# Routing matmuls moved to float32r operands, with new rounded copies, a two-part weight list and SBUF space taken back for them

A Trainium2 kernel in raw Bass, reviewed for correctness before it was run.

## The reference

~~~python
import numpy as np
import jax
import jax.numpy as jnp
def _softmax(x, axis=-1):
    return jax.nn.softmax(x, axis=axis)
def _gelu(x):
    return jax.nn.gelu(x, approximate=True)
def _silu(x):
    return jax.nn.silu(x)
def _sigmoid(x):
    return jax.nn.sigmoid(x)
def _layernorm(x, axis=-1, eps=1e-05):
    m = jnp.mean(x, axis=axis, keepdims=True)
    v = jnp.var(x, axis=axis, keepdims=True)
    return (x - m) / jnp.sqrt(v + eps)
def _scatter_add(tgt, idx, src, axis=0):
    return tgt.at[idx].add(src)
def _segment_sum(src, seg, n):
    return jax.ops.segment_sum(src, seg, n)
kernel_name = 'mk_cond_resid_d2_seqx_r8_5a7c06'
def setup_inputs(seed: int=0):
    np.random.seed(seed)
    _w = jnp.asarray
    def _rec_inputs():
        import jax
        import jax.numpy as jnp
        _rk = jax.random.key(seed)
        x = -0.0002071 + 1 * jax.random.normal(jax.random.fold_in(_rk, 1), (16, 128, 128), jnp.float32)
        _lenS = 128 - jax.random.randint(jax.random.fold_in(_rk, 7), (16,), 0, max(1, 128 // 4) + 1, jnp.int32)
        _lenS2 = 128 - jax.random.randint(jax.random.fold_in(_rk, 8), (16,), 0, max(1, 128 // 4) + 1, jnp.int32)
        cond_8 = jax.random.uniform(jax.random.fold_in(_rk, 11), (16, 8), jnp.float32, 0.0, 0.983423)
        return (x, cond_8)
    x, cond_8 = _rec_inputs()
    def _L0_cond_setup():
        import jax, jax.numpy as jnp
        import numpy as np
        R = 16
        ALPHA = 32.0
        SCALING = ALPHA / R
        key = jax.random.key(seed)
        ks = jax.random.split(key, 6)
        B, T, C, O, E = (16, 1500, 128, 128, 8)
        x = jax.random.normal(ks[0], (B, T, C), dtype=jnp.float32)
        w = jax.random.uniform(ks[1], (B, E), dtype=jnp.float32)
        W_base = jax.random.normal(ks[2], (O, C), dtype=jnp.float32) * 0.02
        b_base = jax.random.normal(ks[3], (O,), dtype=jnp.float32) * 0.02
        As = jax.random.normal(ks[4], (E, R, C), dtype=jnp.float32) * 0.02
        Bs = jax.random.normal(ks[5], (E, O, R), dtype=jnp.float32) * 0.02
        return {'x': x, 'w': w, 'W_base': W_base, 'b_base': b_base, 'As': As, 'Bs': Bs}
    _L0_cond_all = _L0_cond_setup()
    _L0_cond_in = {k: v for k, v in _L0_cond_all.items() if k in ('W_base', 'b_base', 'As', 'Bs')}
    del _L0_cond_all
    def _L1_cond_setup():
        import jax, jax.numpy as jnp
        import numpy as np
        TOP_K = 2
        NUM_MOE_LAYERS = 12
        def _gemma_mlp(x, gate_w, up_w, down_w):
            g = jnp.einsum('bsh,hi->bsi', x, gate_w)
            u = jnp.einsum('bsh,hi->bsi', x, up_w)
            return jnp.einsum('bsi,ih->bsh', jax.nn.gelu(g, approximate=True) * u, down_w)
        key = jax.random.key(seed)
        ks = jax.random.split(key, 8)
        B, S, H, I, E = (32, 32, 128, 512, 8)
        std = 0.02
        return {'x': jax.random.normal(ks[0], (B, S, H), jnp.float32), 'router_logits': jax.random.normal(ks[1], (B, E), jnp.float32), 'skill_gate': jax.random.normal(ks[2], (E, H, I), jnp.float32) * std, 'skill_up': jax.random.normal(ks[3], (E, H, I), jnp.float32) * std, 'skill_down': jax.random.normal(ks[4], (E, I, H), jnp.float32) * std, 'shared_gate': jax.random.normal(ks[5], (H, I), jnp.float32) * std, 'shared_up': jax.random.normal(ks[6], (H, I), jnp.float32) * std, 'shared_down': jax.random.normal(ks[7], (I, H), jnp.float32) * std}
    _L1_cond_all = _L1_cond_setup()
    _L1_cond_in = {k: v for k, v in _L1_cond_all.items() if k in ('skill_gate', 'skill_up', 'skill_down', 'shared_gate', 'shared_up', 'shared_down')}
    del _L1_cond_all
    return {'x': x, 'cond_8': cond_8, 'L0_cond_W_base': _L0_cond_in['W_base'], 'L0_cond_b_base': _L0_cond_in['b_base'], 'L0_cond_As': _L0_cond_in['As'], 'L0_cond_Bs': _L0_cond_in['Bs'], 'L1_cond_skill_gate': _L1_cond_in['skill_gate'], 'L1_cond_skill_up': _L1_cond_in['skill_up'], 'L1_cond_skill_down': _L1_cond_in['skill_down'], 'L1_cond_shared_gate': _L1_cond_in['shared_gate'], 'L1_cond_shared_up': _L1_cond_in['shared_up'], 'L1_cond_shared_down': _L1_cond_in['shared_down']}
def reference(x, cond_8, L0_cond_W_base, L0_cond_b_base, L0_cond_As, L0_cond_Bs, L1_cond_skill_gate, L1_cond_skill_up, L1_cond_skill_down, L1_cond_shared_gate, L1_cond_shared_up, L1_cond_shared_down):
    import jax
    import jax.numpy as jnp
    def _L0_cond_ref(x, w, W_base, b_base, As, Bs):
        import jax, jax.numpy as jnp
        import numpy as np
        R = 16
        ALPHA = 32.0
        SCALING = ALPHA / R
        out = jnp.einsum('btc,oc->bto', x, W_base) + b_base
        h = jnp.einsum('btc,erc->bter', x, As)
        lora = jnp.einsum('bter,eor,be->bto', h, Bs, w)
        return out + lora * SCALING
    def _L1_cond_ref(x, router_logits, skill_gate, skill_up, skill_down, shared_gate, shared_up, shared_down):
        import jax, jax.numpy as jnp
        import numpy as np
        TOP_K = 2
        NUM_MOE_LAYERS = 12
        def _gemma_mlp(x, gate_w, up_w, down_w):
            g = jnp.einsum('bsh,hi->bsi', x, gate_w)
            u = jnp.einsum('bsh,hi->bsi', x, up_w)
            return jnp.einsum('bsi,ih->bsh', jax.nn.gelu(g, approximate=True) * u, down_w)
        B = x.shape[0]
        E = skill_gate.shape[0]
        rw = jax.nn.softmax(router_logits.astype(jnp.float32), axis=-1)
        w, sel = jax.lax.top_k(rw, TOP_K)
        w = w / w.sum(axis=-1, keepdims=True)
        w = w.astype(x.dtype)
        scale = 1.0 / NUM_MOE_LAYERS
        w = scale * w + (1.0 - scale) * jax.lax.stop_gradient(w)
        dense_w = jnp.zeros((B, E), x.dtype).at[jnp.arange(B)[:, None], sel].add(w)
        def step(acc, params):
            g, u, d, we = params
            return (acc + we[:, None, None] * _gemma_mlp(x, g, u, d), None)
        out, _ = jax.lax.scan(step, jnp.zeros_like(x), (skill_gate, skill_up, skill_down, dense_w.T))
        out = out + _gemma_mlp(x, shared_gate, shared_up, shared_down)
        return out
    x = x + _L0_cond_ref(x, cond_8, L0_cond_W_base, L0_cond_b_base, L0_cond_As, L0_cond_Bs)
    x = x + _L1_cond_ref(x, cond_8, L1_cond_skill_gate, L1_cond_skill_up, L1_cond_skill_down, L1_cond_shared_gate, L1_cond_shared_up, L1_cond_shared_down)
    return x
_drawn_inputs = setup_inputs
def setup_inputs(seed=0):
    import zlib
    import numpy as np
    out = dict(_drawn_inputs(seed))
    spreads = {}
    factors = {'L0_cond_b_base': 2.833,
     'L1_cond_skill_gate': 6.454,
     'L1_cond_skill_up': 6.373,
     'L1_cond_skill_down': 6.376,
     'L1_cond_shared_gate': 4.61,
     'L1_cond_shared_up': 4.525,
     'L1_cond_shared_down': 4.518}
    for name, (base, spread) in spreads.items():
        noise = np.random.default_rng([zlib.crc32(name.encode()), seed]).standard_normal(out[name].shape)
        drawn = base * np.exp(spread * noise) if base else spread * noise
        out[name] = jnp.asarray(drawn.astype(out[name].dtype))
    for name, factor in factors.items():
        out[name] = (out[name] * factor).astype(out[name].dtype)
    return out
~~~

## The kernel before

This version passed the check below.

Parts that the change does not touch are left out, as marked.

~~~python
from contextlib import ExitStack
import concourse.bass as bass
from concourse import mybir
F32 = mybir.dt.float32
F32R = mybir.dt.float32r
U32 = mybir.dt.uint32
I32 = mybir.dt.int32
ALU = mybir.AluOpType
ACT = mybir.ActivationFunctionType
AXIS_X = mybir.AxisListType.X
LORA_SCALING = 2.0
GRAD_SCALE = 1.0 / 12.0
def lora_then_top2_moe(nc, x, cond, W_base, b_base, As, Bs, ex_gate, ex_up, ex_down,
                       sh_gate, sh_up, sh_down, out):
    B, S, H = x.shape
    E, _, I = ex_gate.shape
    R = As.shape[1]
    P = 128
    assert S == P and H == P and E * R == P and I == 512
    GB = I // S
    NG = B // GB
    NC = I // P
    WARM_UP = 5
    DN = NC * H
    GU = 4 * I
    G_HI, U_HI = 0, 2 * I
    NU = NG * NC
    NP = 12
    NF, NL = 4, 4
    NS = NF + NL
    PB = NU + NF
    LB = PB + 2 * NP
    LEFT = 2 * NP
    NBUF = 3
    RT_WEIGHTS = 11
    with ExitStack() as ctx:
        def sb(name, shape, dt=F32):
            return ctx.enter_context(nc.sbuf_tensor(name, shape, dt))
        def sem(name):
            return ctx.enter_context(nc.semaphore(name))
        cond_sb = sb("cond_sb", [B, E])
        a_sb = sb("a_sb", [P, H])
        b_nat = sb("b_nat", [H, E, R])
        w_nat = sb("w_nat", [H, H])
        bias = sb("bias", [H, 1])
        ident = sb("ident", [P, P])
        ones = sb("ones", [B, P])
        zeros = sb("zeros", [P, P])
        bT = sb("bT", [P, H])
        wT = sb("wT", [H, H])
        cond_er = sb("cond_er", [B, E, R])
        lora_s = sb("lora_s", [P, B])
        top8 = sb("top8", [B, 8])
        top_idx = sb("top_idx", [B, 8], U32)
        top_idxf = sb("top_idxf", [B, 4])
        rt = sb("rt", [B, 32])
        iota = sb("iota", [B, 32])
        thr = sb("thr", [B, 8])
        bcol = sb("bcol", [B, 1])
        ltri = sb("ltri", [B, B])
        upick = sb("upick", [B, 3, 8])
        memb = sb("memb", [B, 2, B])
        memb_sum = sb("memb_sum", [B, B])
        rank_n = sb("rank_n", [B, 2, B])
        n_ge = sb("n_ge", [B, B, 8])
        half = sb("half", [B, B])
        par = sb("par", [B, B])
        starts = sb("starts", [B, 3, 8])
        pos_e = sb("pos_e", [B, 4, 8])
        pos_ke = sb("pos_ke", [B, 2, 8])
        pos = sb("pos", [B, 2])
        single = sb("single", [B, 2])
        twice = sb("twice", [B, 4])
        left_rank = sb("left_rank", [B, 4])
        lp = sb("lp", [B, 16])
        rows = sb("rows", [B, 2, 3, 32])
        wlist = sb("wlist", [P, 32])
        idx = sb("idx", [1, 64], I32)
        two_b = sb("two_b", [1, 17], I32)
        slot_eb = sb("slot_eb", [1, NP], I32)
        six_b = sb("six_b", [1, 4], I32)
        four_b = sb("four_b", [1, 2], I32)
        two_e = sb("two_e", [1, 4], I32)
        four_e = sb("four_e", [1, 2], I32)
        xn = sb("xn", [P, B, H])
        xT = sb("xT", [P, B, S])
        work = sb("work", [P, 4, I])
        x1s = sb("x1s", [P, B, 2, S], F32R)
# ... lines 89 to 93 left out
        wexd = sb("wexd", [P, E * DN])
        hT_hi = sb("hT_hi", [P, 2, I], F32R)
        with nc.sbuf_tensor("sB", [P, NG, GB, H], F32) as sB:
            pass
        hT_lo = sb("hT_lo", [P, 2, I], F32R)
        xs = sb("xs", [P, NBUF, S])
        wstd = sb("wstd", [P, NBUF, 2, DN], F32R)
        with nc.sbuf_tensor("raw_ex", [P, E, 2, I], F32) as raw_ex:
            pass
        wst = sb("wst", [P, NBUF, GU], F32R)
        xp = sb("xp", [P, NBUF, 2, 2, S], F32R)
        ob = sb("ob", [P, 4, H])
        raw_sh = sst[:, NBUF - 1, :].rearrange("p (k n) -> p k n", k=2)
        def f32(ap):
            return ap.bitcast(F32)
        bank = [ctx.enter_context(nc.psum_tensor(f"bank{i}", [P, I], F32)) for i in range(8)]
        gate_ps = [bank[0], bank[1]]
        up_ps = [bank[2], bank[3], bank[4]]
        shared_ps = bank[5]
        slot_ps = [bank[5], bank[6], bank[7]]
        single_ps = [bank[6], bank[7], bank[6], bank[7], bank[7], bank[5], bank[7], bank[6]]
        merge_ps = [bank[5], bank[6]]
        count_ps = bank[3]
        start_ps = bank[6]
        rank_ps = bank[7]
        list_ps = bank[6]
        ld_small = [sem(f"ld_{n}") for n in ("cond", "a", "b", "w", "bias")]
        ld_cond, ld_a, ld_b, ld_w, ld_bias = ld_small
# ... lines 122 to 127 left out
        zeros_ready = sem("zeros_ready")
        consts = sem("consts")
        const_fill = sem("const_fill")
        rt_step = sem("rt_step")
# ... lines 132 to 186 left out
        def x1_lo(g):
            return x1s[:, bass.ds(g * GB, GB), 1, :]
        SINGLES = list(range(NU, PB)) + list(range(LB, LB + NL))
        def split_count(t):
            return t + (1 - NF)
        def down_at(eng, n):
            return eng.snap(eng.value_load(idx[0:1, bass.ds(n, 1)], min_val=0, max_val=E - 1) * DN)
        def batch_at(eng, n):
            return eng.value_load(idx[0:1, bass.ds(n + 32, 1)], min_val=0, max_val=B - 1)
        def read(eng, table, n, top):
            return eng.value_load(table[0:1, bass.ds(n, 1)], min_val=0, max_val=top - 1)
        P_PAD, P_TWO_B, P_SLOT_EB, P_TWO_E, P_FOUR_E, P_FOUR_B, P_SIX_PART, P_SIX_B = range(1, 9)
        S_MEMB, S_PAR, S_POS, S_CLASS, S_ROWS = 3, 5, 11, 16, 32
        block = ctx.enter_context(nc.Block())
        @block.sync
        def _(sp):
            sp.dma_start(b_nat[:, :, :], Bs.rearrange("e o r -> o e r")).then_inc(ld_b, 16)
            sp.dma_start(xn[:, 0:GB, :], x[0:GB].rearrange("b s h -> s b h")).then_inc(ld_x[0], 16)
            sp.dma_start(w_nat[:, :], W_base).then_inc(ld_w, 16)
            def load_x(g):
                sp.dma_start(xn[:, g * GB:(g + 1) * GB, :],
                             x[g * GB:(g + 1) * GB].rearrange("b s h -> s b h")).then_inc(ld_x[g], 16)
            load_x(1)
            sp.dma_start(raw_sh[:, 0, :], sh_gate).then_inc(ld_sh_gate, 16)
            load_x(2)
# ... lines 212 to 259 left out
            for i in range(NL):
                sp.wait_ge(res_done, i + 1)
                sp.dma_start(out[bass.ds(last[i], 1)].rearrange("b s h -> s (b h)"), ob[:, i, :]).then_inc(st_out, 16)
            sp.wait_ge(st_out, 16 * (NG + NL))
        @block.gpsimd
        def _(pool):
            pool.memset(ident[:, :], 0.0).then_inc(const_fill, 1)
            pool.memset(ones[:, :], 1.0).then_inc(const_fill, 1)
            pool.memset(upick[:, :, :], 2.0).then_inc(const_fill, 1)
            pool.memset(ltri[:, :], 1.0).then_inc(const_fill, 1)
            pool.wait_ge(const_fill, 1)
            pool.affine_select(out=ident[:, :], in_=ident[:, :], compare_op=ALU.not_equal, fill=1.0,
                               base=0, pattern=[[-1, P]], channel_multiplier=1).then_inc(consts, 1)
            pool.iota(iota[:, :], pattern=[[1, 32]], base=0, channel_multiplier=0,
                      allow_small_or_imprecise_dtypes=True).then_inc(consts, 1)
            pool.wait_ge(const_fill, 4)
            pool.affine_select(out=ltri[:, :], in_=ltri[:, :], compare_op=ALU.is_gt, fill=0.0,
                               base=0, pattern=[[1, B]], channel_multiplier=-1).then_inc(consts, 1)
            pool.affine_select(out=upick[:, 0, :], in_=upick[:, 0, :], compare_op=ALU.is_gt, fill=0.0,
                               base=0, pattern=[[1, 8]], channel_multiplier=-1).then_inc(consts, 1)
            pool.affine_select(out=upick[:, 1, :], in_=upick[:, 1, :], compare_op=ALU.is_gt, fill=0.0,
                               base=0, pattern=[[-1, 8]], channel_multiplier=1).then_inc(consts, 1)
            pool.affine_select(out=upick[:, 2, :], in_=upick[:, 2, :], compare_op=ALU.is_equal, fill=0.0,
                               base=0, pattern=[[-1, 8]], channel_multiplier=1).then_inc(consts, 1)
            pool.iota(thr[:, :], pattern=[[2, 8]], base=2, channel_multiplier=0,
                      allow_small_or_imprecise_dtypes=True).then_inc(consts, 1)
            pool.iota(bcol[:, :], pattern=[[0, 1]], base=0, channel_multiplier=1,
                      allow_small_or_imprecise_dtypes=True).then_inc(consts, 1)
            pool.wait_ge(consts, 8)
            pool.wait_ge(rt_step, 4)
            for k in range(2):
                pool.tensor_scalar(memb[:, k, :], iota[:, 0:B], top_idxf[:, k:k + 1], None, ALU.is_equal
                                   ).then_inc(sort_step, 1)
            pool.wait_ge(sort_step, 2)
            pool.tensor_tensor(memb_sum[:, :], memb[:, 0, :], memb[:, 1, :], ALU.add).then_inc(sort_step, 1)
            pool.wait_ge(setup_sb, 2)
            for g in range(2, NG):
                pool.tensor_tensor(sB[:, g, :, :],
                                   bT[:, :].rearrange("p (a o) -> p a o", a=1).to_broadcast([P, GB, H]),
                                   lora_s[:, g * GB:(g + 1) * GB].rearrange("p (b a) -> p b a", a=1)
                                   .to_broadcast([P, GB, H]), ALU.mult).then_inc(sB_later, 1)
            pool.wait_ge(sh_hi, 1)
            pool.tensor_tensor(wsh[:, I:2 * I], raw_sh[:, 0, :], f32(wsh[:, 0:I]), ALU.subtract).then_inc(sh_glo, 1)
            pool.wait_ge(ld_sh_down, 16)
            pool.tensor_copy(wshd[:, 0, :, :], raw_shd[:, :, :]).then_inc(sh_dhi, 1)
            pool.wait_ge(sh_dhi, 1)
            pool.tensor_tensor(wshd[:, 1, :, :], raw_shd[:, :, :], f32(wshd[:, 0, :, :]), ALU.subtract).then_inc(sh_dlo, 1)
            def x1_whole(g):
                pool.wait_ge(x1lo_ready, g + 1)
                pool.tensor_tensor(total[:, g * GB:(g + 1) * GB, :], f32(x1_hi(g)), f32(x1_lo(g)), ALU.add
                                   ).then_inc(x1_ready, 1)
            def up_lo(e, after):
                pool.wait_ge(ex_hi, 2 * e + 2)
                pool.wait_ge(ex_glo, after)
                pool.tensor_tensor(wex[:, e * GU + U_HI + I:(e + 1) * GU], raw_ex[:, e, 1, :],
                                   f32(wex[:, e * GU + U_HI:e * GU + U_HI + I]), ALU.subtract).then_inc(ex_ulo, 1)
            x1_whole(0)
            pool.wait_ge(x1_ps, NG)
            pool.memset(base[:, :, :], 0.0).then_inc(base_zero, 1)
            pool.wait_ge(sort_sum, 2)
            pool.tensor_scalar(par[:, :], half[:, :], -2.0, None, ALU.mult).then_inc(sort_step, 1)
            pool.wait_ge(sort_step, 4)
            pool.tensor_tensor(par[:, :], par[:, :], rank_n[:, 1, :], ALU.add).then_inc(sort_step, 1)
            pool.wait_ge(sort_sb, 2)
            pool.tensor_tensor(pos_e[:, 0, :], rank_n[:, 0, 0:8], starts[:, 2, :], ALU.subtract).then_inc(sort_step, 1)
            pool.tensor_tensor(pos_e[:, 1, :], rank_n[:, 0, 0:8], starts[:, 0, :], ALU.add).then_inc(sort_step, 1)
            pool.wait_ge(sort_step, 6)
            pool.tensor_scalar(pos_e[:, 0, :], pos_e[:, 0, :], 0.0, None, ALU.is_equal).then_inc(sort_step, 1)
            pool.wait_ge(sort_step, 8)
            pool.tensor_tensor(pos_e[:, 2, :], pos_e[:, 0, :], starts[:, 1, :], ALU.mult).then_inc(sort_step, 1)
            pool.wait_ge(sort_step, 9)
            pool.tensor_tensor(pos_e[:, 3, :], pos_e[:, 1, :], pos_e[:, 2, :], ALU.add).then_inc(sort_step, 1)
            pool.wait_ge(sort_step, 10)
            pool.tensor_tensor(pos_ke[:, :, :], memb[:, :, 0:8],
                               pos_e[:, 3, :].rearrange("p (a e) -> p a e", a=1).to_broadcast([B, 2, 8]),
                               ALU.mult).then_inc(sort_step, 1)
            pool.wait_ge(sort_sum, 3)
            pool.tensor_scalar(single[:, :], pos[:, :], float(LEFT), None, ALU.is_ge).then_inc(sort_step, 1)
            pool.wait_ge(sort_step, 12)
            pool.tensor_tensor(twice[:, 0:1], single[:, 0:1], single[:, 1:2], ALU.mult).then_inc(sort_step, 1)
            pool.tensor_tensor(twice[:, 2:3], single[:, 0:1], single[:, 1:2], ALU.add).then_inc(sort_step, 1)
            pool.wait_ge(sort_step, 14)
            pool.tensor_scalar(twice[:, 3:4], twice[:, 0:1], -2.0, None, ALU.mult).then_inc(sort_step, 1)
            pool.wait_ge(sort_step, 15)
            pool.tensor_tensor(twice[:, 1:2], twice[:, 2:3], twice[:, 3:4], ALU.add).then_inc(sort_step, 1)
            x1_whole(1)
            up_lo(0, 1)
            up_lo(1, 2)
            pool.wait_ge(sort_sb, 3)
            pool.tensor_tensor(lp[:, 0:1], left_rank[:, 1:2], left_rank[:, 2:3], ALU.add).then_inc(sort_step, 1)
            pool.tensor_tensor(lp[:, 1:2], left_rank[:, 0:1], left_rank[:, 2:3], ALU.subtract).then_inc(sort_step, 1)
            pool.wait_ge(sort_step, 18)
            pool.tensor_tensor(lp[:, 2:3], left_rank[:, 0:1], lp[:, 0:1], ALU.subtract).then_inc(sort_step, 1)
            pool.tensor_scalar(lp[:, 4:5], lp[:, 1:2], lp[:, 0:1], 8.0, ALU.subtract, ALU.add).then_inc(sort_step, 1)
            pool.tensor_scalar(lp[:, 5:6], lp[:, 0:1], float(LEFT), None, ALU.add).then_inc(sort_step, 1)
            pool.wait_ge(sort_step, 21)
            pool.tensor_copy(lp[:, 3:4], lp[:, 4:5]).then_inc(sort_step, 1)
            pool.wait_ge(sort_step, 22)
            pool.tensor_scalar(lp[:, 6:8], lp[:, 2:4], twice[:, 0:1], lp[:, 5:6], ALU.mult, ALU.add).then_inc(sort_step, 1)
            pool.wait_ge(sort_step, 23)
            pool.tensor_tensor(lp[:, 8:10], lp[:, 6:8], pos[:, :], ALU.subtract).then_inc(sort_step, 1)
            pool.wait_ge(sort_step, 24)
            pool.tensor_tensor(lp[:, 10:12], lp[:, 8:10], single[:, :], ALU.mult).then_inc(sort_step, 1)
            pool.wait_ge(sort_step, 25)
            pool.tensor_tensor(lp[:, 12:14], lp[:, 10:12], pos[:, :], ALU.add).then_inc(sort_step, 1)
            pool.wait_ge(sort_step, 26)
            pool.wait_ge(rt_step, RT_WEIGHTS)
            for k in range(2):
                for i, value in enumerate((top_idxf[:, k:k + 1], bcol[:, 0:1], rt[:, 22 + k:23 + k])):
                    pool.tensor_scalar(rows[:, k, i, :], iota[:, :], lp[:, 12 + k:13 + k], value,
                                       ALU.is_equal, ALU.mult).then_inc(sort_step, 1)
            x1_whole(2)
            up_lo(2, 4)
            up_lo(3, 5)
            x1_whole(3)
            up_lo(4, 5)
            def stage_single(s):
                if s >= NBUF:
                    pool.wait_ge(up_done, SINGLES[s - NBUF] + 1)
                b = batch_at(pool, LEFT + s)
                pool.tensor_tensor(xs[:, s % NBUF, :], f32(x1s[:, bass.ds(b, 1), 0, :]).rearrange("p a s -> p (a s)"),
                                   f32(x1s[:, bass.ds(b, 1), 1, :]).rearrange("p a s -> p (a s)"), ALU.add
                                   ).then_inc(xs_ready, 1)
            def stage_slot(p, j):
                both = read(pool, slot_eb, p, E * B * B)
                for n, b in enumerate(((both // B) % B, both % B)):
                    pool.tensor_copy(xp[:, j, :, n, :],
                                     f32(x1s[:, bass.ds(b, 1), :, :]).rearrange("p a v s -> p (a v) s")
                                     ).then_inc(xp_ready, 1)
            def down_lo(p, j):
                e0 = pool.snap(read(pool, slot_eb, p, E * B * B) // (B * B) * DN)
                pool.wait_ge(wd_hi_done, p + 1)
                pool.tensor_tensor(wstd[:, j, 1, :], wexd[:, bass.ds(e0, DN)], f32(wstd[:, j, 0, :]),
                                   ALU.subtract).then_inc(wd_lo_done, 1)
            pool.wait_ge(lists_ready, 2)
            pool.wait_ge(x1lo_ready, NG)
# ... lines 396 to 418 left out
        def _(act):
# ... lines 420 to 423 left out
            act.activation(rt[:, 8:16], top8[:, :], ACT.Exp, bias=rt[:, 0:1],
                           accum_out=rt[:, 1:2]).then_inc(exp_done, 1)
            def copy_xT(g):
                act.wait_ge(xT_ps, g + 1)
                act.copy(xT[:, g * GB:(g + 1) * GB, :], bank[4 + g][:, :].rearrange("p (b s) -> p b s", b=GB)
                         ).then_inc(xT_ready, 1)
            def split_x1_hi(g):
                act.wait_ge(x1_ps, g + 1)
                act.activation(x1_hi(g), bank[4 + g][:, :].rearrange("p (b s) -> p b s", b=GB), ACT.Identity,
                               bias=bias[:, 0:1]).then_inc(x1hi_ready, 1)
            act.wait_ge(sort_mm, 1)
            act.copy(rank_n[:, :, :], count_ps[0:B, 0:2 * B].rearrange("p (a b) -> p a b", a=2)).then_inc(sort_sb, 1)
            copy_xT(0)
            act.wait_ge(exp_done, 1)
            act.activation(rt[:, 24:25], rt[:, 8:9], ACT.Gelu_apprx_tanh).then_inc(gelu_table, 1)
            copy_xT(1)
            act.wait_ge(ld_sh_gate, 16)
# ... lines 441 to 465 left out
            def shared_group(g):
                for c in range(NC):
# ... lines 468 to 473 left out
                    if g == 0 and c == 2:
                        act.wait_ge(sort_mm, 2)
                        act.copy(starts[:, :, :], start_ps[0:B, 0:24].rearrange("p (a b) -> p a b", a=3)
                                 ).then_inc(sort_sb, 1)
# ... lines 478 to 481 left out
                    if g == 1 and c == 2:
                        act.wait_ge(sort_mm, 3)
                        act.copy(left_rank[:, :], rank_ps[0:B, 0:4]).then_inc(sort_sb, 1)
                    if g == 3 and c == 0:
                        act.wait_ge(sort_mm, 4)
                        act.copy(wlist[:, :], list_ps[:, 64:96]).then_inc(lists_ready, 1)
            def down_hi(p, j, e0):
                if not (isinstance(p, int) and p < NBUF):
# ... lines 490 to 519 left out
        def _(dve):
            dve.memset(zeros[:, :], 0.0).then_inc(zeros_ready, 1)
            dve.wait_ge(ld_cond, 16)
            dve.tensor_scalar(cond_er[:, :, :], cond_sb[:, :].rearrange("b (e a) -> b e a", a=1).to_broadcast([B, E, R]),
                              LORA_SCALING, None, ALU.mult).then_inc(cond_er_ready, 1)
            dve.max(top8[:, :], cond_sb[:, :]).then_inc(rt_step, 1)
            dve.wait_ge(rt_step, 1)
            dve.max_index(top_idx[:, :], top8[:, :], cond_sb[:, :]).then_inc(rt_step, 1)
            dve.tensor_scalar(rt[:, 0:1], top8[:, 0:1], -1.0, None, ALU.mult).then_inc(rt_step, 1)
            dve.wait_ge(rt_step, 2)
            dve.tensor_copy(top_idxf[:, 0:2], top_idx[:, 0:2]).then_inc(rt_step, 1)
            def router_weights():
                dve.wait_ge(exp_done, 1)
                dve.reciprocal(rt[:, 2:3], rt[:, 1:2]).then_inc(rt_step, 1)
                dve.wait_ge(rt_step, 5)
                dve.tensor_scalar(rt[:, 16:18], rt[:, 8:10], rt[:, 2:3], None, ALU.mult).then_inc(rt_step, 1)
            def router_sum():
                dve.wait_ge(rt_step, 6)
                dve.tensor_tensor(rt[:, 3:4], rt[:, 16:17], rt[:, 17:18], ALU.add).then_inc(rt_step, 1)
                dve.wait_ge(rt_step, 7)
                dve.reciprocal(rt[:, 4:5], rt[:, 3:4]).then_inc(rt_step, 1)
                dve.wait_ge(rt_step, 8)
                dve.tensor_scalar(rt[:, 18:20], rt[:, 16:18], rt[:, 4:5], None, ALU.mult).then_inc(rt_step, 1)
                dve.wait_ge(rt_step, 9)
                dve.tensor_scalar(rt[:, 20:22], rt[:, 18:20], GRAD_SCALE, None, ALU.mult).then_inc(rt_step, 1)
                dve.wait_ge(rt_step, 10)
                dve.scalar_tensor_tensor(rt[:, 22:24], rt[:, 18:20], 1.0 - GRAD_SCALE, rt[:, 20:22],
                                         ALU.mult, ALU.add).then_inc(rt_step, 1)
            def scale_B(g, bT=bT):
                dve.tensor_tensor(sB[:, g, :, :],
                                  bT[:, :].rearrange("p (a o) -> p a o", a=1).to_broadcast([P, GB, H]),
                                  lora_s[:, g * GB:(g + 1) * GB].rearrange("p (b a) -> p b a", a=1)
                                  .to_broadcast([P, GB, H]), ALU.mult).then_inc(sB_ready, 1)
            def w_eff(g):
                dve.wait_ge(delta_ps, g + 1)
                dve.tensor_tensor(work[:, g, :].rearrange("p (b o) -> p b o", b=GB),
                                  bank[g][:, :].rearrange("p (b o) -> p b o", b=GB),
                                  wT[:, :].rearrange("p (a o) -> p a o", a=1).to_broadcast([P, GB, H]),
                                  ALU.add).then_inc(weff_ready, 1)
            def split_x1_lo(g):
                dve.wait_ge(x1hi_ready, g + 1)
                dve.scalar_tensor_tensor(x1_lo(g), bank[4 + g][:, :].rearrange("p (b s) -> p b s", b=GB), bias[:, 0:1],
                                         f32(x1_hi(g)), ALU.add, ALU.subtract).then_inc(x1lo_ready, 1)
            dve.wait_ge(setup_ps, 1)
            dve.tensor_copy(lora_s[:, :], bank[5][:, 0:B]).then_inc(setup_sb, 1)
# ... lines 565 to 571 left out
            dve.wait_ge(setup_ps, 3)
            dve.wait_ge(consts, 1)
            dve.tensor_tensor(wT[:, :], bank[6][:, 0:H], ident[:, :], ALU.add).then_inc(setup_sb, 1)
            dve.wait_ge(setup_sb, 3)
            w_eff(0)
# ... lines 577 to 580 left out
            dve.tensor_tensor(wsh[:, 3 * I:4 * I], raw_sh[:, 1, :], f32(wsh[:, 2 * I:3 * I]),
                              ALU.subtract).then_inc(sh_lo, 1)
            dve.wait_ge(ld_bias, 16)
            split_x1_lo(0)
# ... lines 585 to 587 left out
            def gated(t, q, u):
                dve.wait_ge(up_done, t + 1)
                dve.wait_ge(gelu_done, t + 1)
                dve.tensor_tensor(up_ps[u][:, :], up_ps[u][:, :], gelu_sb[q], ALU.mult).then_inc(h_done, 1)
            def gated_single(s):
                t = SINGLES[s]
                dve.wait_ge(up_done, t + 1)
                dve.wait_ge(gelu_done, t + 1)
                if s >= 2:
                    dve.wait_ge(down_done, SINGLES[s - 2] + 1)
                dve.tensor_tensor(h_sb[t % 2], up_ps[t % 3][:, :], gelu_sb[t % 2], ALU.mult).then_inc(h_done, 1)
            def split_h_lo(t, q, u, count):
                dve.wait_ge(hi_done, count)
                if isinstance(t, int) and PB <= t < PB + 2:
                    dve.wait_ge(down_done, NU)
                elif not (isinstance(t, int) and t < 2):
                    dve.wait_ge(down_done, t - 1)
                dve.tensor_tensor(hT_lo[:, q, :], up_ps[u][:, :], f32(hT_hi[:, q, :]), ALU.subtract).then_inc(lo_done, 1)
            def gate_lo(e):
                dve.wait_ge(ex_hi, 2 * e + 1)
                dve.tensor_tensor(wex[:, e * GU + I:e * GU + 2 * I], raw_ex[:, e, 0, :],
                                  f32(wex[:, e * GU:e * GU + I]), ALU.subtract).then_inc(ex_glo, 1)
            def sum_group(g):
                dve.wait_ge(down_done, NC * g + NC)
# ... lines 612 to 615 left out
            def pack(out, high, places, low):
                dve.scalar_tensor_tensor(out, high, float(places), low, ALU.mult, ALU.add).then_inc(packs, 1)
            def shared_group(g):
                for c in range(NC):
# ... lines 620 to 626 left out
                        sum_group(g - 1)
                    if g > 0 and c >= 2:
                        gate_lo(2 * g - 1 + c - 2)
                    if g == 0 and c == 0:
                        dve.wait_ge(consts, 8)
                        dve.wait_ge(sort_sb, 1)
                        dve.tensor_tensor(n_ge[:, :, :],
                                          rank_n[:, 1, :].rearrange("p (b a) -> p b a", a=1).to_broadcast([B, B, 8]),
                                          thr[:, :].rearrange("p (a r) -> p a r", a=1).to_broadcast([B, B, 8]),
                                          ALU.is_ge).then_inc(sort_sum, 1)
                        dve.wait_ge(sort_sum, 1)
                        dve.tensor_reduce(half[:, :], n_ge[:, :, :], AXIS_X, ALU.add).then_inc(sort_sum, 1)
                    if g == 0 and c == 2:
                        gate_lo(0)
                    if g == 0 and c == 3:
                        dve.wait_ge(sort_step, S_POS)
                        dve.tensor_reduce(pos[:, :], pos_ke[:, :, :], AXIS_X, ALU.add).then_inc(sort_sum, 1)
                    if g == 2 and c == 0:
                        dve.memset(two_b[:, 0:1], 0.0).then_inc(packs, 1)
                    if g == 3 and c == 0:
                        dve.wait_ge(lists_ready, 1)
                        dve.tensor_copy(idx[:, :], list_ps[0:1, 0:64]).then_inc(lists_ready, 1)
                        dve.wait_ge(lists_ready, 2)
                        dve.wait_ge(packs, P_PAD)
                        pack(two_b[:, 1:17], idx[:, 32:64:2], B, idx[:, 33:64:2])
# ... lines 652 to 663 left out
            def add_single(s, b):
# ... lines 665 to 670 left out
                dve.scalar_tensor_tensor(of_b, single_ps[s][:, 0:H], wlist[:, LEFT + s:LEFT + s + 1], of_b,
                                         ALU.mult, ALU.add).then_inc(acc_done, 1)
            def of_four(word):
                return [dve.snap(word // B ** 3), dve.snap(word // (B * B) % B), dve.snap(word // B % B), dve.snap(word % B)]
            def of_two(word):
                return [dve.snap(word // B % B), dve.snap(word % B)]
            def add_slot(p, j, where):
                dve.wait_ge(down_done, 2 * p + (PB + 2))
                dve.wait_ge(acc_done, 2 * p + NF)
                for n in range(2):
                    of_b = total[:, bass.ds(where[n], 1), :].rearrange("p a s -> p (a s)")
                    dve.scalar_tensor_tensor(of_b, slot_ps[j][:, n * S:(n + 1) * S], wlist[:, bass.ds(2 * p + n, 1)],
                                             of_b, ALU.mult, ALU.add).then_inc(acc_done, 1)
            def three_slots(i):
                for j in range(NBUF):
# ... lines 686 to 703 left out
            def result(s, b):
# ... lines 705 to 707 left out
                dve.scalar_tensor_tensor(ob[:, s - NF, :], single_ps[s][:, 0:H], wlist[:, LEFT + s:LEFT + s + 1], of_b,
                                         ALU.mult, ALU.add).then_inc(res_done, 1)
            for g in range(NG):
                shared_group(g)
# ... lines 712 to 743 left out
        def _(pe):
            pe.wait_ge(zeros_ready, 1)
            for _ in range(WARM_UP):
                pe.matmul(bank[2][:, 0:P], zeros[:, :], zeros[:, :], start=True, stop=True)
            pe.wait_ge(consts, 1)
            pe.wait_ge(cond_er_ready, 1)
            pe.transpose(bank[5][:, 0:B], cond_er[:, :, :].rearrange("b e r -> b (e r)"), ident[0:B, 0:B]
# ... lines 751 to 754 left out
            def x_transposes(g):
                pe.wait_ge(ld_x[g], 16)
                for j in range(GB):
                    mm = pe.transpose(bank[4 + g][:, j * S:(j + 1) * S], xn[:, g * GB + j, :], ident[:, :])
                mm.then_inc(xT_ps, 1)
            def delta_w(g):
                if g < 2:
# ... lines 762 to 764 left out
                pe.matmul(bank[g][:, :], a_sb[:, :], sB[:, g, :, :].rearrange("p b o -> p (b o)"),
                          start=True, stop=True).then_inc(delta_ps, 1)
            def first_layer(g):
                pe.wait_ge(weff_ready, g + 1)
                pe.wait_ge(xT_ready, g + 1)
                for j in range(GB):
                    mm = pe.matmul(bank[4 + g][:, j * S:(j + 1) * S], work[:, g, j * H:(j + 1) * H],
                                   xT[:, g * GB + j, :], start=True, stop=True)
                mm.then_inc(x1_ps, 1)
            def sort_counts():
                pe.wait_ge(consts, 8)
                pe.wait_ge(sort_step, S_MEMB)
                pe.matmul(count_ps[0:B, 0:B], ltri[:, :], memb_sum[:, :], start=True, stop=True)
                pe.matmul(count_ps[0:B, B:2 * B], memb_sum[:, :], ones[:, 0:B], start=True, stop=True).then_inc(sort_mm, 1)
            def sort_starts():
                pe.wait_ge(sort_sum, 2)
                pe.wait_ge(sort_step, S_PAR)
                pe.wait_ge(x1lo_ready, NG)
                pe.matmul(start_ps[0:B, 0:24], half[:, :], upick[:, :, :].rearrange("p a e -> p (a e)"),
                          start=True, stop=False)
                pe.matmul(start_ps[0:B, 8:16], par[:, :], ltri[:, 0:8], start=False, stop=True).then_inc(sort_mm, 1)
            def sort_singles():
                pe.wait_ge(sort_step, S_CLASS)
                pe.matmul(rank_ps[0:B, 0:2], ltri[:, :], twice[:, 0:2], start=True, stop=True)
                pe.matmul(rank_ps[0:B, 2:4], ones[:, 0:B], twice[:, 0:2], start=True, stop=True).then_inc(sort_mm, 1)
            def sort_lists():
                pe.wait_ge(sort_step, S_ROWS)
                for k in range(2):
                    mm = pe.matmul(list_ps[:, 0:96], ones[:, :], rows[:, k, :, :].rearrange("b v n -> b (v n)"),
                                   start=(k == 0), stop=(k == 1))
                mm.then_inc(sort_mm, 1)
            sort_counts()
            x_transposes(0)
            pe.wait_ge(ld_w, 16)
            pe.transpose(bank[6][:, 0:H], w_nat[:, :], ident[:, :]).then_inc(setup_ps, 1)
            pe.wait_ge(ld_a, 16)
            delta_w(0)
            pe.wait_ge(setup_sb, 3)
            x_transposes(1)
            delta_w(1)
            first_layer(0)
            delta_w(2)
# ... lines 807 to 813 left out
            def gate_up_shared(g, c):
# ... lines 815 to 820 left out
                for first, ps, done in ((G_HI, gate_ps[q], gate_done), (U_HI, up_ps[t % 3], up_done)):
# ... lines 822 to 830 left out
                    pe.matmul(ps[:, :], w_hi, x1_lo(g), start=False, stop=False)
                    pe.matmul(ps[:, :], w_lo, x1_hi(g), start=False, stop=True).then_inc(done, 1)
            def down_shared(g, c):
                q = c % 2
# ... lines 835 to 863 left out
            def gate_up_single(s):
# ... lines 865 to 873 left out
                for k, ps, done in ((0, gate_ps[t % 2], gate_done), (1, up_ps[t % 3], up_done)):
                    for c in range(NC):
                        mm = pe.matmul(ps[:, c * S:(c + 1) * S], sst[:, j, k * I + c * P:k * I + (c + 1) * P],
                                       xs[:, s % NBUF, :], start=True, stop=True)
                    mm.then_inc(done, 1)
            def down_single(s, e0):
                t = SINGLES[s]
# ... lines 881 to 890 left out
                for c in range(NC):
                    mm = pe.matmul(single_ps[s][:, 0:H], h_sb[t % 2][:, c * S:(c + 1) * S],
                                   wexd[:, bass.ds(e0 + c * H, H)], start=(c == 0), stop=(c == NC - 1))
                mm.then_inc(down_done, 1)
            def gate_up_slot(p, j, n):
                t = 2 * p + (PB + n)
                pe.wait_ge(h_done, t - 1)
                for first, ps, done in ((G_HI, gate_ps[n], gate_done), (U_HI, up_ps[(PB + 2 * j + n) % 3], up_done)):
                    if first == U_HI and not (isinstance(t, int) and t < PB + 3):
                        pe.wait_ge(lo_done, split_count(t - 3))
                    for cc in range(2):
# ... lines 902 to 909 left out
                        mm = pe.matmul(of_c, w_lo, x_hi, start=False, stop=True)
                    mm.then_inc(done, 1)
            def down_slot(p, j, n):
                pe.wait_ge(lo_done, split_count(2 * p + (PB + n)))
# ... lines 914 to 921 left out
                for cc in range(2):
# ... lines 923 to 930 left out
                    mm = pe.matmul(ps, w_lo, h_hi, start=False, stop=(c == NC - 1))
                mm.then_inc(down_done, 1)
            def slot(p, j, turn):
                for n in range(2):
# ... lines 935 to 940 left out
            def merge_transposes(g):
                if g >= 2:
                    pe.wait_ge(merged, g - 1)
                for j in range(GB):
                    mm = pe.transpose(merge_ps[g % 2][:, j * H:(j + 1) * H], total[:, g * GB + j, :], ident[:, :])
                mm.then_inc(merge_mm, 1)
            pe.wait_ge(sh_glo, 1)
            pe.wait_ge(sh_lo, 1)
# ... lines 949 to 989 left out
_INS = ["x", "cond_8", "L0_cond_W_base", "L0_cond_b_base", "L0_cond_As", "L0_cond_Bs",
        "L1_cond_skill_gate", "L1_cond_skill_up", "L1_cond_skill_down",
        "L1_cond_shared_gate", "L1_cond_shared_up", "L1_cond_shared_down"]
_OUTS = [((16, 128, 128), "float32")]
def kernel(**inputs):
# ... lines 995 to 1000 left out
    for name in _INS:
        a = _np.ascontiguousarray(inputs[name])
        arrays[f"in_{name}_dram"] = a
        args.append(nc.dram_tensor(f"in_{name}_dram", a.shape, _mybir.dt.from_np(a.dtype), kind="ExternalInput").ap())
    for i, (shape, dtype) in enumerate(_OUTS):
        dt = _mybir.dt.from_np(_np.dtype(dtype))
        args.append(nc.dram_tensor(f"out_{i}_dram", shape, dt, kind="ExternalOutput").ap())
# ... lines 1008 to 1011 left out
~~~

## The change

The matmuls of `sort_starts`, `sort_singles` and `sort_lists` now take float32r operands instead of plain float32. Small integers and 0/1 masks are exact in that format. The two routing weights are split into a rounded part and a remainder, and both are accumulated into the same PSUM columns. Space for the new copies comes from laying `n_ge` under `rows` and from using the first plane of `ob` as the zero operand of the warm-up matmuls.

~~~diff
--- before.py
+++ after.py
@@ -44,9 +44,8 @@
         w_nat = sb("w_nat", [H, H])
         bias = sb("bias", [H, 1])
         ident = sb("ident", [P, P])
         ones = sb("ones", [B, P])
-        zeros = sb("zeros", [P, P])
         bT = sb("bT", [P, H])
         wT = sb("wT", [H, H])
         cond_er = sb("cond_er", [B, E, R])
         lora_s = sb("lora_s", [P, B])
@@ -58,23 +57,30 @@
         thr = sb("thr", [B, 8])
         bcol = sb("bcol", [B, 1])
         ltri = sb("ltri", [B, B])
         upick = sb("upick", [B, 3, 8])
+        ltri_r = sb("ltri_r", [B, B], F32R)
+        upick_r = sb("upick_r", [B, 3, 8], F32R)
+        ones_r = sb("ones_r", [B, P], F32R)
         memb = sb("memb", [B, 2, B])
         memb_sum = sb("memb_sum", [B, B])
         rank_n = sb("rank_n", [B, 2, B])
-        n_ge = sb("n_ge", [B, B, 8])
         half = sb("half", [B, B])
-        par = sb("par", [B, B])
+        half_r = sb("half_r", [B, B], F32R)
+        par_r = sb("par", [B, B], F32R)
         starts = sb("starts", [B, 3, 8])
         pos_e = sb("pos_e", [B, 4, 8])
         pos_ke = sb("pos_ke", [B, 2, 8])
         pos = sb("pos", [B, 2])
         single = sb("single", [B, 2])
         twice = sb("twice", [B, 4])
+        twice_r = sb("twice_r", [B, 2], F32R)
         left_rank = sb("left_rank", [B, 4])
         lp = sb("lp", [B, 16])
-        rows = sb("rows", [B, 2, 3, 32])
+        with nc.sbuf_tensor("n_ge", [B, B, 8], F32) as n_ge:
+            pass
+        rows = sb("rows", [B, 2, 4, 32], F32R)
+        w_parts = sb("w_parts", [B, 2, 2], F32R)
         wlist = sb("wlist", [P, 32])
         idx = sb("idx", [1, 64], I32)
         two_b = sb("two_b", [1, 17], I32)
         slot_eb = sb("slot_eb", [1, NP], I32)
@@ -102,8 +108,9 @@
             pass
         wst = sb("wst", [P, NBUF, GU], F32R)
         xp = sb("xp", [P, NBUF, 2, 2, S], F32R)
         ob = sb("ob", [P, 4, H])
+        zeros = ob[:, 0, :]
         raw_sh = sst[:, NBUF - 1, :].rearrange("p (k n) -> p k n", k=2)
         def f32(ap):
             return ap.bitcast(F32)
         bank = [ctx.enter_context(nc.psum_tensor(f"bank{i}", [P, I], F32)) for i in range(8)]
@@ -195,9 +202,9 @@
             return eng.value_load(idx[0:1, bass.ds(n + 32, 1)], min_val=0, max_val=B - 1)
         def read(eng, table, n, top):
             return eng.value_load(table[0:1, bass.ds(n, 1)], min_val=0, max_val=top - 1)
         P_PAD, P_TWO_B, P_SLOT_EB, P_TWO_E, P_FOUR_E, P_FOUR_B, P_SIX_PART, P_SIX_B = range(1, 9)
-        S_MEMB, S_PAR, S_POS, S_CLASS, S_ROWS = 3, 5, 11, 16, 32
+        S_MEMB, S_PAR, S_POS, S_CLASS, S_ROWS = 3, 5, 11, 17, 37
         block = ctx.enter_context(nc.Block())
         @block.sync
         def _(sp):
             sp.dma_start(b_nat[:, :, :], Bs.rearrange("e o r -> o e r")).then_inc(ld_b, 16)
@@ -291,8 +298,11 @@
                 pool.tensor_scalar(memb[:, k, :], iota[:, 0:B], top_idxf[:, k:k + 1], None, ALU.is_equal
                                    ).then_inc(sort_step, 1)
             pool.wait_ge(sort_step, 2)
             pool.tensor_tensor(memb_sum[:, :], memb[:, 0, :], memb[:, 1, :], ALU.add).then_inc(sort_step, 1)
+            pool.tensor_copy(ltri_r[:, :], ltri[:, :]).then_inc(consts, 1)
+            pool.tensor_copy(ones_r[:, :], ones[:, :]).then_inc(consts, 1)
+            pool.tensor_copy(upick_r[:, :, :], upick[:, :, :]).then_inc(consts, 1)
             pool.wait_ge(setup_sb, 2)
             for g in range(2, NG):
                 pool.tensor_tensor(sB[:, g, :, :],
                                    bT[:, :].rearrange("p (a o) -> p a o", a=1).to_broadcast([P, GB, H]),
@@ -316,11 +326,11 @@
             x1_whole(0)
             pool.wait_ge(x1_ps, NG)
             pool.memset(base[:, :, :], 0.0).then_inc(base_zero, 1)
             pool.wait_ge(sort_sum, 2)
-            pool.tensor_scalar(par[:, :], half[:, :], -2.0, None, ALU.mult).then_inc(sort_step, 1)
+            pool.tensor_scalar(par_r[:, :], half[:, :], -2.0, None, ALU.mult).then_inc(sort_step, 1)
             pool.wait_ge(sort_step, 4)
-            pool.tensor_tensor(par[:, :], par[:, :], rank_n[:, 1, :], ALU.add).then_inc(sort_step, 1)
+            pool.tensor_tensor(par_r[:, :], f32(par_r[:, :]), rank_n[:, 1, :], ALU.add).then_inc(sort_step, 1)
             pool.wait_ge(sort_sb, 2)
             pool.tensor_tensor(pos_e[:, 0, :], rank_n[:, 0, 0:8], starts[:, 2, :], ALU.subtract).then_inc(sort_step, 1)
             pool.tensor_tensor(pos_e[:, 1, :], rank_n[:, 0, 0:8], starts[:, 0, :], ALU.add).then_inc(sort_step, 1)
             pool.wait_ge(sort_step, 6)
@@ -332,41 +342,48 @@
             pool.wait_ge(sort_step, 10)
             pool.tensor_tensor(pos_ke[:, :, :], memb[:, :, 0:8],
                                pos_e[:, 3, :].rearrange("p (a e) -> p a e", a=1).to_broadcast([B, 2, 8]),
                                ALU.mult).then_inc(sort_step, 1)
-            pool.wait_ge(sort_sum, 3)
+            pool.wait_ge(sort_sum, 4)
             pool.tensor_scalar(single[:, :], pos[:, :], float(LEFT), None, ALU.is_ge).then_inc(sort_step, 1)
             pool.wait_ge(sort_step, 12)
             pool.tensor_tensor(twice[:, 0:1], single[:, 0:1], single[:, 1:2], ALU.mult).then_inc(sort_step, 1)
             pool.tensor_tensor(twice[:, 2:3], single[:, 0:1], single[:, 1:2], ALU.add).then_inc(sort_step, 1)
             pool.wait_ge(sort_step, 14)
             pool.tensor_scalar(twice[:, 3:4], twice[:, 0:1], -2.0, None, ALU.mult).then_inc(sort_step, 1)
             pool.wait_ge(sort_step, 15)
             pool.tensor_tensor(twice[:, 1:2], twice[:, 2:3], twice[:, 3:4], ALU.add).then_inc(sort_step, 1)
+            pool.wait_ge(sort_step, 16)
+            pool.tensor_copy(twice_r[:, :], twice[:, 0:2]).then_inc(sort_step, 1)
             x1_whole(1)
             up_lo(0, 1)
             up_lo(1, 2)
             pool.wait_ge(sort_sb, 3)
             pool.tensor_tensor(lp[:, 0:1], left_rank[:, 1:2], left_rank[:, 2:3], ALU.add).then_inc(sort_step, 1)
             pool.tensor_tensor(lp[:, 1:2], left_rank[:, 0:1], left_rank[:, 2:3], ALU.subtract).then_inc(sort_step, 1)
-            pool.wait_ge(sort_step, 18)
+            pool.wait_ge(sort_step, 19)
             pool.tensor_tensor(lp[:, 2:3], left_rank[:, 0:1], lp[:, 0:1], ALU.subtract).then_inc(sort_step, 1)
             pool.tensor_scalar(lp[:, 4:5], lp[:, 1:2], lp[:, 0:1], 8.0, ALU.subtract, ALU.add).then_inc(sort_step, 1)
             pool.tensor_scalar(lp[:, 5:6], lp[:, 0:1], float(LEFT), None, ALU.add).then_inc(sort_step, 1)
-            pool.wait_ge(sort_step, 21)
+            pool.wait_ge(sort_step, 22)
             pool.tensor_copy(lp[:, 3:4], lp[:, 4:5]).then_inc(sort_step, 1)
-            pool.wait_ge(sort_step, 22)
+            pool.wait_ge(sort_step, 23)
             pool.tensor_scalar(lp[:, 6:8], lp[:, 2:4], twice[:, 0:1], lp[:, 5:6], ALU.mult, ALU.add).then_inc(sort_step, 1)
-            pool.wait_ge(sort_step, 23)
+            pool.wait_ge(sort_step, 24)
             pool.tensor_tensor(lp[:, 8:10], lp[:, 6:8], pos[:, :], ALU.subtract).then_inc(sort_step, 1)
-            pool.wait_ge(sort_step, 24)
+            pool.wait_ge(sort_step, 25)
             pool.tensor_tensor(lp[:, 10:12], lp[:, 8:10], single[:, :], ALU.mult).then_inc(sort_step, 1)
-            pool.wait_ge(sort_step, 25)
+            pool.wait_ge(sort_step, 26)
             pool.tensor_tensor(lp[:, 12:14], lp[:, 10:12], pos[:, :], ALU.add).then_inc(sort_step, 1)
-            pool.wait_ge(sort_step, 26)
+            pool.wait_ge(sort_step, 27)
             pool.wait_ge(rt_step, RT_WEIGHTS)
+            pool.tensor_copy(w_parts[:, 0, :], rt[:, 22:24]).then_inc(sort_step, 1)
+            pool.wait_ge(sort_step, 28)
+            pool.tensor_tensor(w_parts[:, 1, :], rt[:, 22:24], f32(w_parts[:, 0, :]), ALU.subtract).then_inc(sort_step, 1)
+            pool.wait_ge(sort_step, 29)
             for k in range(2):
-                for i, value in enumerate((top_idxf[:, k:k + 1], bcol[:, 0:1], rt[:, 22 + k:23 + k])):
+                for i, value in enumerate((top_idxf[:, k:k + 1], bcol[:, 0:1], f32(w_parts[:, 0, k:k + 1]),
+                                           f32(w_parts[:, 1, k:k + 1]))):
                     pool.tensor_scalar(rows[:, k, i, :], iota[:, :], lp[:, 12 + k:13 + k], value,
                                        ALU.is_equal, ALU.mult).then_inc(sort_step, 1)
             x1_whole(2)
             up_lo(2, 4)
@@ -635,8 +652,10 @@
                                           thr[:, :].rearrange("p (a r) -> p a r", a=1).to_broadcast([B, B, 8]),
                                           ALU.is_ge).then_inc(sort_sum, 1)
                         dve.wait_ge(sort_sum, 1)
                         dve.tensor_reduce(half[:, :], n_ge[:, :, :], AXIS_X, ALU.add).then_inc(sort_sum, 1)
+                        dve.wait_ge(sort_sum, 2)
+                        dve.tensor_copy(half_r[:, :], half[:, :]).then_inc(sort_sum, 1)
                     if g == 0 and c == 2:
                         gate_lo(0)
                     if g == 0 and c == 3:
                         dve.wait_ge(sort_step, S_POS)
@@ -776,23 +795,26 @@
                 pe.wait_ge(sort_step, S_MEMB)
                 pe.matmul(count_ps[0:B, 0:B], ltri[:, :], memb_sum[:, :], start=True, stop=True)
                 pe.matmul(count_ps[0:B, B:2 * B], memb_sum[:, :], ones[:, 0:B], start=True, stop=True).then_inc(sort_mm, 1)
             def sort_starts():
-                pe.wait_ge(sort_sum, 2)
+                pe.wait_ge(sort_sum, 3)
+                pe.wait_ge(consts, 11)
                 pe.wait_ge(sort_step, S_PAR)
                 pe.wait_ge(x1lo_ready, NG)
-                pe.matmul(start_ps[0:B, 0:24], half[:, :], upick[:, :, :].rearrange("p a e -> p (a e)"),
+                pe.matmul(start_ps[0:B, 0:24], half_r[:, :], upick_r[:, :, :].rearrange("p a e -> p (a e)"),
                           start=True, stop=False)
-                pe.matmul(start_ps[0:B, 8:16], par[:, :], ltri[:, 0:8], start=False, stop=True).then_inc(sort_mm, 1)
+                pe.matmul(start_ps[0:B, 8:16], par_r[:, :], ltri_r[:, 0:8], start=False, stop=True).then_inc(sort_mm, 1)
             def sort_singles():
                 pe.wait_ge(sort_step, S_CLASS)
-                pe.matmul(rank_ps[0:B, 0:2], ltri[:, :], twice[:, 0:2], start=True, stop=True)
-                pe.matmul(rank_ps[0:B, 2:4], ones[:, 0:B], twice[:, 0:2], start=True, stop=True).then_inc(sort_mm, 1)
+                pe.matmul(rank_ps[0:B, 0:2], ltri_r[:, :], twice_r[:, 0:2], start=True, stop=True)
+                pe.matmul(rank_ps[0:B, 2:4], ones_r[:, 0:B], twice_r[:, 0:2], start=True, stop=True).then_inc(sort_mm, 1)
             def sort_lists():
                 pe.wait_ge(sort_step, S_ROWS)
                 for k in range(2):
-                    mm = pe.matmul(list_ps[:, 0:96], ones[:, :], rows[:, k, :, :].rearrange("b v n -> b (v n)"),
-                                   start=(k == 0), stop=(k == 1))
+                    pe.matmul(list_ps[:, 0:96], ones_r[:, :], rows[:, k, 0:3, :].rearrange("b v n -> b (v n)"),
+                              start=(k == 0), stop=False)
+                for k in range(2):
+                    mm = pe.matmul(list_ps[:, 64:96], ones_r[:, :], rows[:, k, 3, :], start=False, stop=(k == 1))
                 mm.then_inc(sort_mm, 1)
             sort_counts()
             x_transposes(0)
             pe.wait_ge(ld_w, 16)
~~~

## The check

The check is the build for the chip, then a run in the instruction-level simulator with its race detector on. The run must end, and the outputs must be finite and agree with the reference within bounds. The ways it can end:

A. it passes
B. a data race: two accesses to the same memory (SBUF, PSUM or DRAM) that nothing orders, a PSUM bank conflict among them
C. a semaphore race: a wait that different increments can meet, or an increment or clear that is not ordered with a wait and can change what the wait sees
D. deadlock or hang: instructions wait on each other for ever, whether the build finds the cycle, the simulator stops, or the run times out
E. NaN or inf turns up in an output or on the way
F. wrong values: finite, but they differ from the reference by more than the check allows
G. a read of memory that was never written or still holds another tile's data, or an access out of bounds
H. the build refuses the kernel: no space, an operand or instruction that the hardware rules do not allow, or a check of the builder such as low-precision accumulation
I. the chip stops the program with an error

## The review, before the run

**Least trusted: `zeros = ob[:, 0, :]`.** `ob` does not have its bytes to itself before the end of the kernel. `raw_ex` is opened and closed with `pass`, so `wst`, `xp` and `ob` are allocated over it.

- `raw_ex` is 8·2·512·4 = 32768 bytes per partition.
- `wst` is 3·2048·4 = 24576, `xp` is 3·2·2·128·4 = 6144 and `ob` is 4·128·4 = 2048. Together they are exactly 32768.
- `ob` therefore covers bytes 30720..32767 of `raw_ex`, which is `raw_ex[:, 7, 1, :]`, the raw up weights of expert 7. The new `zeros` is its first 128 columns.

Three accesses now meet on those bytes early in the kernel:

- VectorE writes them with `dve.memset(zeros[:, :], 0.0)`.
- TensorE reads them in the `WARM_UP` matmuls. `zeros_ready` orders this pair.
- The load of expert 7's up weights writes them by DMA.

Nothing visible orders that load after the memset or the warm-up. `zeros_ready` is awaited in the shown code only by TensorE, and the warm-up matmuls increment nothing. The visible head of the sync queue issues loads with no wait. `raw_ex` previously held the first use of its bytes, so its loads needed none. The diff adds no wait to any loading engine.

In time the warm-up probably ends long before expert 7 arrives, so values would survive. A happens-before detector would still report the overlap. The escape is an existing wait in the omitted load lines that follows TensorE work.

The late use of `ob` is safe. `result` runs after many TensorE completions, and those follow the warm-up in TensorE program order.

**`n_ge` under `rows`.** `n_ge` takes 512 bytes and `rows` takes 1024, so only `rows` overlaps it. The last `n_ge` read is the reduce that raises `sort_sum` to 2. GpSimd passes `wait_ge(sort_sum, 2)` well before writing `rows`. Safe.

**`sort_step` counts.**
- `twice[:, 1:2]` is 16 and the `twice_r` copy is 17 = `S_CLASS`.
- The two first `lp` ops give 19, the next three 22, and the chain then reaches 27.
- `w_parts` gives 28 and 29, and eight `rows` writes give 37 = `S_ROWS`.
- Every shifted wait matches, and `S_POS` stays 11.

**`sort_sum` counts.** `n_ge` is 1, the reduce 2, `half_r` 3 and `pos` 4. VectorE waits for 2 before the copy, so GpSimd's wait for 2 still means the reduce. TensorE waits for 3 and GpSimd for 4. Safe.

**`consts`.** The three copies raise it from 8 to 11, and GpSimd has already waited for 8. A wait for 8 therefore cannot be met by a copy. TensorE waits for 11 before the first use of the rounded masks.

**Deadlock.** The `twice_r` copy precedes `x1_whole(1)`, and the mask copies precede `wait_ge(setup_sb, 2)`. No new cycle appears.

**PSUM.** `list_ps` starts once over columns 0:96, then accumulates over 0:96 and 64:96 without a new start. The Trainium skill's PSUM page says such writes add where the bit is set, so hi and lo sum correctly. Closing only part of the started columns already occurred in `sort_starts`.

**Numerics.** The masks, `half`, `par_r`, ranks, expert ids and batch ids are small integers. The weight remainder is taken from the rounded value through `f32(w_parts[:, 0, :])`. `rows` index 2 takes hi and index 3 takes lo. Safe.

**Build rules.** Every float32r operand of the changed matmuls is written through a float32r view, both operands of each changed matmul have that type, and column counts are even (2, 8, 24, 32, 96). Contracting over 16 partitions in this type is new here and is a small risk.

**Space.** About 1016 bytes are added and 1024 are recovered, so padding could matter if SBUF is full to the last bytes.

Chances: A 0.20, B 0.66, C 0.02, D 0.01, E 0.01, F 0.03, G 0.01, H 0.05, I 0.01.

Forecast: B

## The result

The version failed with a data race.

~~~text
RaceCondition: Single-core race (core 0)
WRITE(raw_ex) without proper synchronization with prior op READ(ob) which is PE instruction #5, but this WRITE is only synchronized with PE instructions through #0. The current op is SDMA packets on HWDGE queue of SP (qSPDynamicHW) engines 0,1,2,3,4,5,6,7,8,9,10,11,12,13,14,15 (#24 on engine 0).
Prior Instruction I-2260 :  PE Matmult out=[dt.float32@bank2_set:[[512, 128], [1, 128]]] in=[dt.float32@ob_set:[[512, 128], [1, 128]], dt.float32@ob_set:[[512, 128], [1, 128]]] start_tensor_calc=True stop_tensor_calc=True tile_size=(128, 128) tile_position=(0, 0) 
Current Instruction I-82 :  SP DMACopy out=[dt.float32@raw_ex_set+7680:[[8192, 128], [1, 512]]] in=[dt.float32@in_L1_cond_skill_up_dram_set+458752:[[512, 128], [1, 512]]] queue=qSPDynamicHW mode=Copy oob_is_err=True cce_op=AluOpType.bypass single_packet=False ant_dge_precooked=True  update:S[ld_ex_odd]+=16
~~~

## The repair

A later version passed the same check. Against the failing version:

~~~diff
--- before.py
+++ after.py
@@ -98,24 +98,24 @@
         wshd = sb("wshd", [P, 2, NC, H], F32R)
         wex = sb("wex", [P, E * GU], F32R)
         wexd = sb("wexd", [P, E * DN])
         hT_hi = sb("hT_hi", [P, 2, I], F32R)
         with nc.sbuf_tensor("sB", [P, NG, GB, H], F32) as sB:
             pass
         hT_lo = sb("hT_lo", [P, 2, I], F32R)
         xs = sb("xs", [P, NBUF, S])
         wstd = sb("wstd", [P, NBUF, 2, DN], F32R)
+        zeros = wstd[:, NBUF - 1, 1, 0:P].bitcast(F32)
         with nc.sbuf_tensor("raw_ex", [P, E, 2, I], F32) as raw_ex:
             pass
         wst = sb("wst", [P, NBUF, GU], F32R)
         xp = sb("xp", [P, NBUF, 2, 2, S], F32R)
         ob = sb("ob", [P, 4, H])
-        zeros = ob[:, 0, :]
         raw_sh = sst[:, NBUF - 1, :].rearrange("p (k n) -> p k n", k=2)
         def f32(ap):
             return ap.bitcast(F32)
         bank = [ctx.enter_context(nc.psum_tensor(f"bank{i}", [P, I], F32)) for i in range(8)]
         gate_ps = [bank[0], bank[1]]
         up_ps = [bank[2], bank[3], bank[4]]
         shared_ps = bank[5]
         slot_ps = [bank[5], bank[6], bank[7]]
         single_ps = [bank[6], bank[7], bank[6], bank[7], bank[7], bank[5], bank[7], bank[6]]
~~~

## Which parts matter

Each of these was run through the same check:

- only the part of the repair at lines 107 to 107 (from `with nc.sbuf_tensor("raw_ex", [P, E, 2, I], F32) as raw_ex:`) of the failing version: failed with a data race, as before

## Why

The fault is the line `zeros = ob[:, 0, :]`. `ob` does not own its bytes early in the kernel. `raw_ex` is opened with `with nc.sbuf_tensor("raw_ex", [P, E, 2, I], F32) as raw_ex:` and closed at once with `pass`. The next tensors, `wst`, `xp` and `ob`, are therefore laid over it.

Per partition, `raw_ex` has 8·2·512·4 = 32768 bytes. `wst` takes 3·2048·4 = 24576, `xp` takes 3·2·2·128·4 = 6144 and `ob` takes 4·128·4 = 2048. `ob` starts at byte 24576 + 6144 = 30720, which is element 7680.

The tool's message names exactly this place. The write goes to `raw_ex_set+7680` with 512 elements per partition, and 7680 = 7·1024 + 512. That is `raw_ex[:, 7, 1, :]`, the raw up weights of expert 7, loaded on the SP queue. The source is the tensor of skill up weights at offset 458752 = 7·128·512, which is again expert 7.

The prior read is a 128-column matmul into bank 2 with both operands in `ob`. Of the matmuls shown, that fits only the warm-up, `pe.matmul(bank[2][:, 0:P], zeros[:, :], zeros[:, :], start=True, stop=True)`. The message calls it PE instruction #5. With `WARM_UP = 5`, that fits the last of the five if the count starts at one.

The load is "only synchronized with PE instructions through #0", so it waits for nothing that TensorE has done. That was correct while the load was the first access to those bytes. The version before kept `zeros` in its own tensor, `zeros = sb("zeros", [P, P])`, and passed. The change put an early reader under the load and added no wait to the loading engine.

The repair binds `zeros` to `wstd[:, NBUF - 1, 1, 0:P].bitcast(F32)` and deletes the binding to `ob`. The addition alone failed with a data race, as before. The old assignment stands a few lines further down and rebinds the name to `ob`, so the addition has no effect without the deletion. The deletion alone was not run; it would leave `zeros` without a definition.

The new place has two properties that cure the fault.

- **No alias with an early tensor.** `wstd` is allocated before `raw_ex` and stays live, so `raw_ex` cannot share its bytes. `sB` does overlap the start of `wstd`: it is 8192 bytes and also covers `hT_lo` (4096) and `xs` (1536), which leaves 2560 bytes of `wstd`. The new `zeros` starts at byte (2·2 + 1)·512·4 = 10240 of `wstd`, well clear of it.
- **A late, ordered writer.** The writer shown for that half of `wstd` is `down_lo` on GpSimd. Its definition is followed directly by `pool.wait_ge(lists_ready, 2)`, so every call comes after that wait. In the code shown, `lists_ready` rises only after `sort_mm` reaches 4, which TensorE raises in `sort_lists`, after the warm-up in its own program order.

This is a cure and not a silencing: the bytes have no unordered second user in the code shown, and the check passed.

The rest of the change, with its float32r copies, the split weights, `n_ge` under `rows` and the shifted semaphore counts, is untouched by the repair. The later version passed with it in place, so it has no part in this failure.

Not settled: whether the memset of `zeros` on VectorE was also unordered against the load. The tool names only the TensorE read.

## On a chip

By the code, the missing order is real on a chip too. A warm-up read of half-loaded weights would do no harm, since `delta_w(2)` later overwrites bank 2 with `start=True`, but a `dve.memset(zeros[:, :], 0.0)`, if nothing orders it against the load, could land after it and would then zero 128 columns of expert 7's raw up weights. That needs the first VectorE instruction to run later than a load far down the SP queue (#24 on engine 0), so harm looks unlikely; this rests on the code and the tool message, and no chip run is shown.

## The review in hindsight

The review was right in letter and in cause. The step that decided it was to stop treating `ob` as private memory. It summed `wst`, `xp` and `ob` to "exactly 32768", placed `ob` at bytes 30720..32767 of `raw_ex`, and read that as `raw_ex[:, 7, 1, :]`. The tool's offset 7680 is the same place.

It then asked what orders the load after the warm-up and found that "`zeros_ready` is awaited in the shown code only by TensorE, and the warm-up matmuls increment nothing." It named the one escape, a wait in the left-out load lines that follows TensorE work, and the message's "through #0" rules that out.

It also kept likely timing apart from order: "values would survive", yet the detector would report the overlap. Its counts for `sort_step`, `sort_sum` and `consts`, and its view of `n_ge` under `rows`, stand, since the passing version keeps them.

## What to carry to other kernels

When a scratch operand is moved into an existing tensor to save space, work out in bytes what else lies under that tensor, above all where an allocation is opened and closed with `pass`. A load that was the first access to its bytes may carry no wait, so any new earlier reader or writer there needs its own ordering. For a proposed host, check every other access to the same bytes, under any tensor name, for a wait that orders it against the scratch use, as the shown writer of that half of `wstd` had here. When moving a binding, also look for a later assignment that rebinds the name.
